# A change to a kernel

A Trainium2 kernel in raw Bass. Each change is traced through the code before it is run; then its result is given, and at the end why.

## The inputs

From the reference program:

~~~python
kernel_name = 'mk_prb_d1_jaxref_r8_dca872'
_drawn_inputs = setup_inputs
def setup_inputs(seed: int=0):
    np.random.seed(seed)
    _w = jnp.asarray
    def _L0_attn_setup():
        import jax, jax.numpy as jnp
        import numpy as np
        EMB = 128
        HEADS = 16
        HEAD_SIZE = EMB // HEADS
        B, T = (2, 256)
        key = jax.random.key(seed)
        k1, k2, k3 = jax.random.split(key, 3)
        x = jax.random.normal(k1, (B, T, EMB), dtype=jnp.float32)
        w_qkv = jax.random.normal(k2, (EMB, 3 * EMB), dtype=jnp.float32) * EMB ** (-0.5)
        w_proj = jax.random.normal(k3, (EMB, EMB), dtype=jnp.float32) * EMB ** (-0.5)
        b_proj = jnp.zeros((EMB,), dtype=jnp.float32)
        return {'x': x, 'w_qkv': w_qkv, 'w_proj': w_proj, 'b_proj': b_proj}
    _L0_attn_in = _L0_attn_setup()
    def _L0_ffn_setup():
        import jax, jax.numpy as jnp
        import numpy as np
        HIDDEN = 128
        INTER = 512
        N_EXPERTS = 8
        TOP_K = 2
        INIT_STD = 0.02
        key = jax.random.key(seed)
        ks = jax.random.split(key, 6)
        x = jax.random.normal(ks[0], (2, 128, HIDDEN), dtype=jnp.float32)
        Wg = jax.random.normal(ks[1], (N_EXPERTS, HIDDEN), dtype=jnp.float32) * INIT_STD
        W1 = jax.random.normal(ks[2], (N_EXPERTS, HIDDEN, INTER), dtype=jnp.float32) * INIT_STD
        b1 = jnp.zeros((N_EXPERTS, INTER), dtype=jnp.float32)
        W2 = jax.random.normal(ks[3], (N_EXPERTS, INTER, HIDDEN), dtype=jnp.float32) * INIT_STD
        b2 = jnp.zeros((N_EXPERTS, HIDDEN), dtype=jnp.float32)
        return {'x': x, 'Wg': Wg, 'W1': W1, 'b1': b1, 'W2': W2, 'b2': b2}
    _L0_ffn_in = _L0_ffn_setup()
    _d = {'L0_attn_x': _L0_attn_in['x'], 'L0_attn_w_qkv': _L0_attn_in['w_qkv'], 'L0_attn_w_proj': _L0_attn_in['w_proj'], 'L0_attn_b_proj': _L0_attn_in['b_proj'], 'L0_ffn_Wg': _L0_ffn_in['Wg'], 'L0_ffn_W1': _L0_ffn_in['W1'], 'L0_ffn_b1': _L0_ffn_in['b1'], 'L0_ffn_W2': _L0_ffn_in['W2'], 'L0_ffn_b2': _L0_ffn_in['b2']}
    _x0 = _d['L0_attn_x']
    _d['L0_attn_x'] = jax.random.normal(jax.random.fold_in(jax.random.key(seed), 1), (4, 1024, 128), dtype=_x0.dtype)
    del _x0
    return _d
def setup_inputs(seed=0):
    import zlib
    import numpy as np
    out = dict(_drawn_inputs(seed))
    spreads = {'L0_attn_b_proj': (0.0, 0.1), 'L0_ffn_b1': (0.0, 0.483), 'L0_ffn_b2': (0.0, 0.1)}
    factors = {}
    for name, (base, spread) in spreads.items():
        noise = np.random.default_rng([zlib.crc32(name.encode()), seed]).standard_normal(out[name].shape)
        drawn = base * np.exp(spread * noise) if base else spread * noise
        out[name] = jnp.asarray(drawn.astype(out[name].dtype))
    for name, factor in factors.items():
        out[name] = (out[name] * factor).astype(out[name].dtype)
    return out
~~~

## The kernel

This version passes the check below. Parts that the changes do not touch are left out, as marked.

~~~python
from contextlib import ExitStack
import concourse.bass as bass
import numpy as np
from concourse import mybir
F32 = mybir.dt.float32
F32R = mybir.dt.float32r
I32 = mybir.dt.int32
ACT = mybir.ActivationFunctionType
ALU = mybir.AluOpType
AX = mybir.AxisListType
B, T, C = 4, 1024, 128
TOK = B * T
P = 128
NT = TOK // P
TPB = T // P
H, D = 16, 8
HG = 4
G4 = H // HG
UNITS = B * G4
E, I = 8, 512
CH = I // P
W = 512
EPS = 1e-5
SCALE = float(D) ** -0.5
LOW = -3.0e38
MASKED = -1.0e30
BK = 256
TOPK = 2
NBLK = (TOPK * TOK - E) // BK + E
GB = 4
NGRP = (NBLK + GB - 1) // GB
SLOTS = NBLK * BK
THR = TOK // BK
VD = D + 1
VPAD = 32
K_ID, K_MASK, K_U, K_ONE = 0, P, 2 * P, 3 * P
K_RANK = 4 * P
K_THR = K_RANK + E
K_LOWER = K_THR + THR
K_BLK = K_LOWER + E * E
CONSTS = K_BLK + NGRP * GB
SUB = [(0, j, P * j, W - P * j) for j in range(4)] + [(1, j, W, W) for j in range(4)] + \
      [(1, j, P * j, T - P * j) for j in range(4, TPB)]
NS = len(SUB)
DIAG = [s for s, (c, j, q, n) in enumerate(SUB) if q == P * j]
MAXES = [(i, 0, P * (i + 1), True, 0) for i in range(4)] + \
        [x for i in range(4, TPB) for x in ((i, 0, W, False, 1), (i, W, P * (i + 1) - W, True, 0))]
NM = HG * len(MAXES)
HALF_M = HG * 4
FFN_UNIT = list(range(3, 3 + NGRP))
GROUP_OF = {u: f for f, u in enumerate(FFN_UNIT)}
GATHER_UNIT = FFN_UNIT[-1] + 1
VG_TILES = [list(range(t, min(t + 3, NT))) for t in range(0, NT, 3)]
def blocks_of(f):
    return range(GB * f, min(GB * f + GB, NBLK))
def setup_parts():
    parts = [("weights",), ("stats", 0), ("stats", 1), ("norm", 0), ("xt", 0), ("xt", 1)]
    parts += [("qk", 0, j, c) for c in range(2) for j in range(2)]
    parts += [("relay", n) for n in range(2)] + [("fetch",), ("clear",)]
    parts += [("norm", 1), ("xt", 2), ("stats", 2), ("xt", 3), ("norm", 2), ("stats", 3), ("xt", 4), ("xt", 5),
              ("norm", 3), ("xt", 6), ("xt", 7)]
    maxima = [("max", 0, m) for m in range(NM)]
    vg = [("vg", r) for r in range(len(VG_TILES))]
    for r, part in enumerate(vg):
        parts += maxima[2 * r:2 * r + 2] + [part]
    parts += [("rows", 0, 0), ("top_two",)]
    parts += maxima[22:30] + [("prefix",)] + maxima[30:34] + [("slots",)]
    parts += [("w1", e) for e in range(E)]
    parts += [("scatter", t) for t in range(NT)] + maxima[34:]
    return parts
def unit_parts(n):
    parts, f, nf = [], GROUP_OF.get(n), GROUP_OF.get(n + 1)
    quads = iter(range(NM // HG) if n + 1 < UNITS else ())
    def late_values():
        if n > 0:
            parts.extend([("values", n - 1, NS - 1), ("evacuate", n - 1, 1)])
    def maxima(quad):
        if quad == HALF_M // HG + 1:
            parts.append(("rows", n + 1, 0))
        return [("max", n + 1, HG * quad + h) for h in range(HG)]
    if n == 0:
        parts.append(("relay", 2))
    if n == 1:
        parts.append(("relay", 3))
    if n >= 2 and n + 2 < UNITS:
        parts.append(("relay", n + 2))
    if f is not None:
        for b in blocks_of(f):
            parts.append(("hidden", f, b))
            if b % GB == 1:
                late_values()
            if b % GB in (0, 2) and n + 1 < UNITS:
                parts.extend(maxima(next(quads)))
    if f is not None and f + 1 < NGRP:
        parts.append(("load_up", f + 1))
    for s in range(NS):
        quad = None if f is not None and s in (2, 4) else next(quads, None)
        if quad is None:
            parts.extend([("scores", n, s, 1), ("scores", n, s, 0)])
        else:
            m = maxima(quad)
            parts.extend([m[0], ("scores", n, s, 1), m[1], m[2], ("scores", n, s, 0), m[3]])
        if s == 0 and f is None:
            late_values()
        if s > 0:
            parts.append(("values", n, s - 1))
        if s == 0:
            parts.append(("rows", n, 1))
        if s == 2 and n > 0:
            parts.append(("turn", n - 1, 1))
        if s in (2, 4) and f is not None:
            parts.append(("down", f, s // 2 - 1))
        if s == 4:
            parts.append(("evacuate", n, 0))
            if n % G4 == 0 and n > 0:
                parts.append(("columns", n // G4 - 1, 1))
            if f is not None and f + 1 < NGRP:
                parts.append(("load_down", f + 1))
            if n == 2:
                parts.append(("reload",))
        if s == 6:
            parts.append(("turn", n, 0))
        if s in (5, 7) and (n == 6 or (n % G4 == 0 and n > G4)):
            parts.append(("project", 0 if n == 6 else n // G4 - 1, s // 2 - 2))
        if s in (4, 5, 6, 7) and n % G4 == 1 and n // G4 + 1 < B:
            parts.append(("qk", n // G4 + 1, s % 2, s // 2 - 2))
        if s == 9 and n % G4 == G4 - 1:
            parts.append(("columns", n // G4, 0))
        if s == 11 and n == UNITS - 1:
            parts.append(("project", B - 1, 0))
        if nf is not None and s == 5:
            parts.append(("load_rows", nf))
            if nf == 0:
                parts.extend([("load_up", 0), ("load_down", 0)])
        if nf is not None and s in (8, 10):
            parts.append(("rows_in", nf, s // 2 - 4))
        if GATHER_UNIT <= n <= GATHER_UNIT + 1:
            i = 2 * ((n - GATHER_UNIT) * NS + s)
            parts.extend(("gather", t) for t in range(i, min(i + 2, NT)))
        if n == UNITS - 1 and s in (2, 4, 6, 8):
            parts.append(("combine", s // 2 - 1))
            if s // 2 - 1 < B - 1:
                parts.append(("store", s // 2 - 1))
    return parts
def schedule():
    parts = setup_parts()
    for n in range(UNITS):
        parts += unit_parts(n)
    n = UNITS - 1
    parts += [("values", n, NS - 1), ("evacuate", n, 1), ("turn", n, 1),
              ("columns", B - 1, 1), ("project", B - 1, 1), ("store", B - 1)]
    return parts
SCHED = schedule()
FREES = {"xt": "D", "qk": "D", "vg": "A", "max": "D", "prefix": "D", "rows": "A", "turn": "D", "columns": "A",
         "project": "D", "rows_in": "D", "down": "D"}
AUX = [x for x in SCHED if x[0] in FREES]
AUXI = {x: i for i, x in enumerate(AUX)}
D_AFTER = {x: sum(FREES[y[0]] == "D" for y in AUX[:i + 1]) for i, x in enumerate(AUX)}
A_AFTER = {x: sum(FREES[y[0]] == "A" for y in AUX[:i + 1]) for i, x in enumerate(AUX)}
PAIRS = [x for x in SCHED if x[0] in ("scores", "hidden")]
PAIRI = {x: i for i, x in enumerate(PAIRS)}
HIGH = {x: i for i, x in enumerate(x for x in SCHED if x[0] in ("xt", "qk", "rows_in"))}
NORMS = {x: i for i, x in enumerate(x for x in SCHED if x[0] == "norm")}
STATS = {x: i for i, x in enumerate(x for x in SCHED if x[0] == "stats")}
XT = {x: i for i, x in enumerate(x for x in SCHED if x[0] == "xt")}
VALS = {x: i for i, x in enumerate(x for x in SCHED if x[0] == "values")}
EVAC = {x: i for i, x in enumerate(x for x in SCHED if x[0] == "evacuate")}
SELS = {x: i for i, x in enumerate(x for x in SCHED if x[0] == "scores" and x[2] in DIAG)}
TURNS = {x: i for i, x in enumerate(x for x in SCHED if x[0] == "turn")}
PROJ = {x: i for i, x in enumerate(x for x in SCHED if x[0] == "project")}
ROWS = {x: i for i, x in enumerate(x for x in SCHED if x[0] == "rows")}
RELAYS = [x for x in SCHED if x[0] == "relay"]
GATHERS = {x: i for i, x in enumerate(x for x in SCHED if x[0] == "gather")}
def wait(eng, sem, value):
    if value > 0:
        eng.wait_ge(sem, value)
def bcast(ap, n):
    return ap.unsqueeze(len(ap.shape)).to_broadcast([*ap.shape, n])
def mid(ap, n):
    return ap.unsqueeze(1).to_broadcast([ap.shape[0], n, ap.shape[1]])
def layer_kernel(nc, x, w_qkv, w_proj, b_proj, Wg, W1, b1, W2, b2, consts, out):
    ctx = ExitStack()
    with ctx:
        def sb(name, shape, dt=F32):
            return ctx.enter_context(nc.sbuf_tensor(name, shape, dt))
        def sem(name):
            return ctx.enter_context(nc.semaphore(name))
# ... lines 188 to 198 left out
        xn = sb("xn", [P, NT, C])
        xh, xl = sb("xh", [P, TOK], F32R), sb("xl", [P, TOK], F32R)
        stats = sb("stats", [P, NT, 6])
# ... lines 202 to 213 left out
        hid = sb("hid", [P, GB, CH, BK])
        w1b = [sb(f"w1b{i}", [P, 2, I], F32R) for i in range(GB)]
        w2b = [sb(f"w2b{i}", [P, CH, C]) for i in range(GB)]
        bias = [sb(f"bias{i}", [P, CH + C]) for i in range(GB)]
        xsin = sb("xsin", [P, 2 * GB, C])
        xsh, xsl = sb("xsh", [P, GB * BK], F32R), sb("xsl", [P, GB * BK], F32R)
        ysb = sb("ysb", [P, 2 * GB, C])
        r12 = sb("r12", [P, TOPK, NT])
        posi, eb = sb("posi", [P, TOPK, NT], I32), sb("eb", [1, NGRP * GB], I32)
        w1_in = hid[:, :, :, :].rearrange("p a b c -> p (a b c)").rearrange("p (e i) -> p e i", i=I)
        res = xn
        yg = [xh[:, :].bitcast(F32).rearrange("p (t c) -> p t c", c=C),
              xl[:, :].bitcast(F32).rearrange("p (t c) -> p t c", c=C)]
        tmp = probs[:, :, :, :].rearrange("p a b w -> p (a b w)")
        def gtile(i):
            return tmp[:, i * NT * E:(i + 1) * NT * E].rearrange("p (t e) -> p t e", e=E)
# ... lines 230 to 239 left out
        sc = [ctx.enter_context(nc.psum_tensor(f"sc{i}", [P, 2, W], F32)) for i in range(2)]
        aux = [ctx.enter_context(nc.psum_tensor(f"aux{i}", [P, W], F32)) for i in range(3)]
        ov = ctx.enter_context(nc.psum_tensor("ov", [P, W], F32))
        w1_scr = nc.dram_tensor("w1_scr", [E, P, 2 * I], F32, kind="Internal").ap()
        b_scr = nc.dram_tensor("b_scr", [E, P, CH + C], F32, kind="Internal").ap()
        xs = nc.dram_tensor("xs", [SLOTS, C], F32, kind="Internal").ap()
        ys = nc.dram_tensor("ys", [SLOTS, C], F32, kind="Internal").ap()
# ... lines 247 to 257 left out
        scattered, reloaded, based, gathered = sem("scattered"), [sem(f"reloaded{b}") for b in range(B)], sem("based"), [sem(f"gathered{b}") for b in range(B)]
        relayed = [sem(f"relayed{i}") for i in range(3)]
        aux_ready, aux_d, aux_a, high_done = sem("aux_ready"), sem("aux_d"), sem("aux_a"), sem("high_done")
        sc_ready, sc_done, sel_done, pv_done, ot_evac = sem("sc_ready"), sem("sc_done"), sem("sel_done"), sem("pv_done"), sem("ot_evac")
# ... lines 262 to 265 left out
        down_loaded, ys_stored = [sem(f"down_loaded{i}") for i in range(GB)], [sem(f"ys_stored{i}") for i in range(2)]
        comb1_done, comb2_done, stored = sem("comb1_done"), sem("comb2_done"), sem("stored")
        block = ctx.enter_context(nc.Block())
        def bank(part):
            return aux[AUXI[part] % 3]
        def pair(part):
            return sc[PAIRI[part] % 2]
        @block.sync
        def _(sp):
# ... lines 275 to 287 left out
            for part in SCHED:
                what = part[0]
                if what == "relay":
                    n = part[1]
                    i, rows = n % 3, slice(32 * (n % G4), 32 * (n % G4) + 32)
                    if n < 3:
                        sp.wait_ge(zeroed, 9)
                    else:
                        sp.wait_ge(sc_ready, PAIRI["scores", n - 3, NS - 1, 0] + 1)
                    if n % G4 == 0:
                        sp.wait_ge(aux_d, D_AFTER["qk", n // G4, 1, 1])
                    for r in range(3):
                        sp.dma_start(kT[i][r:P:4, :].bitcast(F32), (kqh, kql, kqh)[r][rows, 0, :].bitcast(F32)) \
# ... lines 301 to 345 left out
                elif what == "load_down":
                    f = part[1]
                    if f == 0:
                        sp.wait_ge(b_stored, 32)
                    for b in blocks_of(f):
                        if b >= GB:
                            sp.wait_ge(aux_d, D_AFTER["down", f - 1, b % GB // 2])
                        sp.dma_start(w2b[b % GB][:, :, :], W2[bass.ds(experts[b], 1)].rearrange("o (c p) h -> p (o c) h", p=P)) \
                            .then_inc(down_loaded[b % GB], 16)
                        sp.dma_start(bias[b % GB][:, :], b_scr[bass.ds(experts[b], 1)].rearrange("o p f -> p (o f)")) \
                            .then_inc(down_loaded[b % GB], 16)
                elif what == "down":
                    f, i = part[1:]
                    nb_ = len([b for b in blocks_of(f) if b % GB // 2 == i])
                    sp.wait_ge(aux_d, D_AFTER[part])
                    row = GB * BK * f + 2 * BK * i
                    sp.dma_start(ys[row:row + BK * nb_].rearrange("(t p) c -> p t c", p=P),
                                 ysb[:, GB * i:GB * i + 2 * nb_, :]).then_inc(ys_stored[i], 16)
                elif what == "store":
                    b = part[1]
# ... lines 366 to 372 left out
        def _(pool):
# ... lines 374 to 379 left out
            for part in SCHED:
# ... lines 381 to 400 left out
                    nc.gpsimd.tensor_tensor(w1b[e % GB][:, 1, :], w1_in[:, e, :], w1b[e % GB][:, 0, :].bitcast(F32),
                                            ALU.subtract).then_inc(w1l_done, 1)
                elif what == "scatter":
                    t = part[1]
                    if t == 0:
                        pool.wait_ge(slots_ready, 1)
                        pool.wait_ge(xn_ready, 2 * B)
                        pool.wait_ge(xs_zero, 16)
                    for k in range(TOPK):
                        nc.gpsimd.indirect_dma_start(
                            out=xs[:, :], out_offset=bass.IndirectOffsetOnAxis(ap=posi[:, k, t:t + 1], axis=0),
                            in_=xn[:, t, :], in_offset=None).then_inc(scattered, 16)
                elif what == "scores" and part[2] in DIAG:
                    s, half = part[2:]
                    pool.wait_ge(sc_done, PAIRI[part] + 1)
                    block_ = probs[:, s % 2, 2 * half:2 * half + 2, 0:P]
                    nc.gpsimd.affine_select(out=block_, in_=block_, compare_op=ALU.is_ge, fill=0.0, base=0,
                                            pattern=[[0, 2], [1, P]], channel_multiplier=-1).then_inc(sel_done, 1)
                elif what == "load_up":
                    f = part[1]
                    if f <= B:
                        b = f - 1
                        if b >= 0:
# ... lines 424 to 426 left out
                            for c in range(2):
                                dst = res[:, TPB * b + 4 * c:TPB * b + 4 * c + 4, :]
                                nc.gpsimd.tensor_tensor(dst, dst, mid(bp[:, :], 4), ALU.add).then_inc(based, 1)
                elif what == "gather":
                    t = part[1]
                    if t == 0:
                        for i in range(2):
                            pool.wait_ge(ys_stored[i], 16 * NGRP)
                        pool.wait_ge(aux_ready, AUXI["qk", B - 1, 1, 1] + 1)
                    for k in range(TOPK):
                        nc.gpsimd.indirect_dma_start(
                            out=yg[k][:, t, :], out_offset=None, in_=ys[:, :],
                            in_offset=bass.IndirectOffsetOnAxis(ap=posi[:, k, t:t + 1], axis=0)) \
                            .then_inc(gathered[t // TPB], 16)
        @block.scalar
        def _(act):
            act.dma_start(cst[:, :], consts).then_inc(c_loaded, 16)
            act.wait_ge(small_zero, 1)
            act.dma_start(small[0:32, :], b1.rearrange("e (c p) -> (e c) p", p=P)).then_inc(s_loaded, 16)
            act.dma_start(small[64:72, :], Wg).then_inc(s_loaded, 16)
            for part in SCHED:
                what = part[0]
# ... lines 449 to 481 left out
                elif what == "rows":
                    act.wait_ge(aux_ready, AUXI[part] + 1)
                    i = ROWS[part]
                    for c in range(2):
                        before = sum(1 for x, k in ROWS.items() if k < i and x[2] == c)
                        wait(act, rows_set[c], 16 * before)
                    nc.scalar.copy(mT[:, :].bitcast(F32R), bank(part)[:, 0:P]).then_inc(aux_a, 1)
                elif what == "scores":
                    n, s, half = part[1:]
                    cols = SUB[s][3]
                    if (n, s, half) == (0, 0, 1):
                        act.wait_ge(slots_ready, 1)
                    act.wait_ge(sc_ready, PAIRI[part] + 1)
                    if s >= 2:
                        act.wait_ge(pv_done, VALS["values", n, s - 2] + 1)
                    elif n > 0:
                        act.wait_ge(pv_done, VALS["values", n - 1, NS - 2 + s] + 1)
                    nc.scalar.activation(probs[:, s % 2, 2 * half:2 * half + 2, 0:cols], pair(part)[:, :, 0:cols],
                                         ACT.Exp).then_inc(sc_done, 1)
                elif what == "hidden":
                    f, b = part[1:]
                    act.wait_ge(sc_ready, PAIRI[part] + 1)
                    act.wait_ge(down_loaded[b % GB], 32 * (f + 1))
                    if f == 0:
                        act.wait_ge(w1l_done, E)
                    else:
                        act.wait_ge(aux_ready, AUXI["down", f - 1, b % GB // 2] + 1)
                    for ch in range(CH):
                        last_ = nc.scalar.activation(hid[:, b % GB, ch, :],
                                                     pair(part)[:, ch // 2, BK * (ch % 2):BK * (ch % 2) + BK],
                                                     ACT.Gelu, bias=bias[b % GB][:, ch:ch + 1])
                    last_.then_inc(sc_done, 1)
                elif what == "evacuate":
                    n, c = part[1:]
# ... lines 516 to 532 left out
        def _(pe):
            def aux_free(part):
                i = AUXI[part] - 3
                if i >= 0:
                    if FREES[AUX[i][0]] == "D":
                        pe.wait_ge(aux_d, D_AFTER[AUX[i]])
                    else:
                        pe.wait_ge(aux_a, A_AFTER[AUX[i]])
            def split_product(out_, wh_, wl_, mh, ml):
                nc.tensor.matmul(out_, wh_, mh, start=True, stop=False)
                nc.tensor.matmul(out_, wh_, ml, start=False, stop=False)
                return nc.tensor.matmul(out_, wl_, mh, start=False, stop=True)
            def split_tokens(dst, tok):
                nc.tensor.matmul(dst, xh[:, tok], wh[:, 2 * C:3 * C + E], start=True, stop=False)
                nc.tensor.matmul(dst, xh[:, tok], wl[:, 2 * C:3 * C + E], start=False, stop=False)
                return nc.tensor.matmul(dst, xl[:, tok], wh[:, 2 * C:3 * C + E], start=False, stop=True)
# ... lines 549 to 551 left out
            for part in SCHED:
# ... lines 553 to 561 left out
                elif what == "qk":
# ... lines 563 to 567 left out
                    split_product(bank(part)[:, :], wh[:, C * j:C * j + C], wl[:, C * j:C * j + C],
                                  xh[:, tok], xl[:, tok]).then_inc(aux_ready, 1)
                elif what == "vg":
                    for i, t in enumerate(VG_TILES[part[1]]):
                        tok = slice(P * t, P * t + P)
                        dst = bank(part)[:, (C + E) * i:(C + E) * (i + 1)]
                        if t == 0:
                            pe.wait_ge(aux_d, D_AFTER["xt", 7])
                        last_ = split_tokens(dst, tok)
                    last_.then_inc(aux_ready, 1)
                elif what == "max":
                    n, m = part[1:]
# ... lines 580 to 590 left out
                elif what == "prefix":
                    pe.wait_ge(cnt_ready, 1)
                    nc.tensor.matmul(bank(part)[:, 0:E], upper, cnt8, start=True, stop=True)
                    nc.tensor.matmul(bank(part)[:, E:2 * E], ones, cnt8, start=True, stop=True).then_inc(aux_ready, 1)
                elif what == "scores":
                    n, s, half = part[1:]
                    _, j, q, cols = SUB[s]
                    wait(pe, sc_done, PAIRI[part] - 1)
                    if half == 1 and s in (0, 4):
                        pe.wait_ge(rows_set[s // 4], 16 * (n + 1))
                    for h in (2 * half, 2 * half + 1):
                        rows = slice(32 * h, 32 * h + 32)
# ... lines 603 to 605 left out
                elif what == "values":
                    n, s = part[1:]
                    c, j, q, cols = SUB[s]
                    if j == 0 and ("evacuate", n - 1 + c, 1 - c) in EVAC:
                        pe.wait_ge(ot_evac, EVAC["evacuate", n - 1 + c, 1 - c] + 1)
                    if s in DIAG:
                        pe.wait_ge(sel_done, SELS["scores", n, s, 0] + 1)
                    else:
                        pe.wait_ge(sc_done, PAIRI["scores", n, s, 0] + 1)
                    for h in range(HG):
                        at = H * VD * (TPB * (n // G4) + j) + VD * (HG * (n % G4) + h)
                        last_ = nc.tensor.matmul(ov[32 * h:32 * h + 32, W - cols:W], v[:, at:at + 32],
# ... lines 618 to 649 left out
                elif what == "hidden":
# ... lines 651 to 655 left out
                    for ch in range(CH):
                        last_ = split_product(pair(part)[:, ch // 2, BK * (ch % 2):BK * (ch % 2) + BK],
                                              w1b[b % GB][:, 0, P * ch:P * ch + P], w1b[b % GB][:, 1, P * ch:P * ch + P],
                                              xsh[:, cols], xsl[:, cols])
                    last_.then_inc(sc_ready, 1)
                elif what == "down":
                    f, i = part[1:]
                    for b in [b for b in blocks_of(f) if b % GB // 2 == i]:
                        pe.wait_ge(sc_done, PAIRI["hidden", f, b] + 1)
                        pe.wait_ge(down_loaded[b % GB], 32 * (f + 1))
                        for u in range(BK // P):
                            t = 2 * (b % 2) + u
                            for ch in range(CH):
                                last_ = nc.tensor.matmul(bank(part)[:, P * t:P * t + P],
                                                         hid[:, b % GB, ch, P * u:P * u + P], w2b[b % GB][:, ch, :],
                                                         start=(ch == 0), stop=(ch == CH - 1))
                    last_.then_inc(aux_ready, 1)
        @block.vector
        def _(dve):
            links = [0]
            def link(ins):
                links[0] += 1
                ins.then_inc(chain, 1)
                dve.wait_ge(chain, links[0])
            def one_hot(dst, values_, top, rank):
                link(nc.vector.reduce_max(top, values_, axis=AX.X))
                link(nc.vector.tensor_tensor(eq, values_, bcast(top, E), ALU.is_equal))
                link(nc.vector.tensor_tensor(eq, eq, mid(rank8, NT), ALU.mult))
                link(nc.vector.reduce_max(rank, eq, axis=AX.X))
                link(nc.vector.tensor_tensor(dst, eq, bcast(rank, E), ALU.is_equal))
            def top_two():
                dve.wait_ge(aux_a, A_AFTER["vg", len(VG_TILES) - 1])
                nc.vector.memset(scan[0], 0.0)
                link(nc.vector.memset(scan[1], 0.0))
                one_hot(first1, logits, top1, c1)
                link(nc.vector.scalar_tensor_tensor(out=rest, in0=first1, scalar=LOW, in1=logits,
                                                    op0=ALU.mult, op1=ALU.add))
                one_hot(first2, rest, top2, c2)
                nc.vector.tensor_tensor(dlt, top2, top1, ALU.subtract).then_inc(dlt_ready, 1)
                sel = scan[0][:, 17:17 + NT, :]
                link(nc.vector.tensor_tensor(sel, first1, first2, ALU.add))
                nc.vector.reduce_sum(cnt8, sel.rearrange("p t e -> p e t"), axis=AX.X).then_inc(cnt_ready, 1)
            def slots():
# ... lines 699 to 724 left out
                nc.vector.tensor_tensor(r12[:, 1, :], ex, r12[:, 0, :], ALU.mult).then_inc(slots_ready, 1)
            def low_part(part, dst, high, cols):
                dve.wait_ge(high_done, HIGH[part] + 1)
                nc.vector.tensor_tensor(dst, bank(part)[:, 0:cols], high.bitcast(F32), ALU.subtract).then_inc(aux_d, 1)
            def negated_maxima(n, c):
                i = 2 * n + c
                dve.wait_ge(aux_d, D_AFTER["max", n, HALF_M - 1 if c == 0 else NM - 1])
                wait(dve, aux_ready, AUXI["rows", n, 0] + 1 if c else (AUXI["rows", n - 1, 1] + 1 if n else 0))
                nc.vector.reduce_max(mrow[:, :, :], maxes[:, 4 * c:4 * c + 4].rearrange("p t s h -> p t h s"),
                                     axis=AX.X).then_inc(mrow_done, 1)
                dve.wait_ge(mrow_done, i + 1)
                hi = mneg[:, :, 0, :].rearrange("p h t -> p t h")
                lo = mneg[:, :, 1, :].rearrange("p h t -> p t h")
                nc.vector.tensor_scalar(hi.bitcast(F32R), mrow[:, :, :], -1.0, None, ALU.mult).then_inc(negh_done, 1)
                dve.wait_ge(negh_done, i + 1)
                nc.vector.scalar_tensor_tensor(out=lo.bitcast(F32R), in0=mrow[:, :, :], scalar=-1.0, in1=hi,
                                               op0=ALU.mult, op1=ALU.subtract).then_inc(mneg_ready, 1)
            nc.vector.memset(maxes[:, :, :, :], LOW)
            for part in SCHED:
# ... lines 744 to 777 left out
                elif what == "max":
# ... lines 779 to 784 left out
                    else:
# ... lines 786 to 788 left out
                        nc.vector.tensor_tensor_reduce(out=junk[:, AUXI[part] % 3, :], in0=bank(part)[:, cols - P:cols],
                                                       in1=cmask, scale=1.0, scalar=LOW, op0=ALU.add, op1=ALU.max,
                                                       accum_out=maxes[:, i, 0, h:h + 1]).then_inc(aux_d, 1)
                    if m == HALF_M - 1:
                        negated_maxima(n, 0)
                    elif m == NM - 1:
                        negated_maxima(n, 1)
                elif what == "top_two":
                    top_two()
                elif what == "prefix":
                    dve.wait_ge(aux_ready, AUXI[part] + 1)
                    nc.vector.tensor_copy(cnts, bank(part)[:, 0:2 * E]).then_inc(aux_d, 1)
                elif what == "slots":
                    slots()
# ... lines 803 to 821 left out
                    cols = P * 2 * len([b for b in blocks_of(f) if b % GB // 2 == i])
                    low_part(part, xsl[:, W * i:W * i + cols], xsh[:, W * i:W * i + cols], cols)
                elif what == "down":
                    f, i = part[1:]
                    dve.wait_ge(aux_ready, AUXI[part] + 1)
                    wait(dve, ys_stored[i], 16 * f)
                    for b in [b for b in blocks_of(f) if b % GB // 2 == i]:
                        t = 2 * (b % 2)
                        last_ = nc.vector.tensor_tensor(
                            ysb[:, GB * i + t:GB * i + t + 2, :],
                            bank(part)[:, P * t:P * t + 2 * P].rearrange("p (t c) -> p t c", c=C),
                            mid(bias[b % GB][:, CH:CH + C], 2), ALU.add)
                    last_.then_inc(aux_d, 1)
                elif what == "combine":
                    b = part[1]
                    dve.wait_ge(gathered[b], 16 * TOPK * TPB)
                    if b < B - 1:
                        dve.wait_ge(aux_d, D_AFTER["project", b, 1])
                    else:
                        dve.wait_ge(based, 2 * B)
# ... lines 842 to 849 left out
_INS = ["L0_attn_x", "L0_attn_w_qkv", "L0_attn_w_proj", "L0_attn_b_proj", "L0_ffn_Wg", "L0_ffn_W1", "L0_ffn_b1",
        "L0_ffn_W2", "L0_ffn_b2"]
def shape_constants():
    c = np.zeros((P, CONSTS), np.float32)
    c[:, K_ID:K_ID + P] = np.eye(P)
    c[:, K_MASK:K_MASK + P] = np.triu(np.full((P, P), MASKED), 1)
    c[:, K_U:K_U + P] = np.triu(np.ones((P, P)), 1)
    c[:, K_ONE:K_ONE + P] = 1
    c[:, K_RANK:K_RANK + E] = np.arange(E, 0, -1)
    c[:, K_THR:K_THR + THR] = BK * np.arange(THR)
    c[:, K_LOWER:K_LOWER + E * E] = np.tril(np.ones((E, E)), -1).reshape(-1)
    c[:, K_BLK:K_BLK + NGRP * GB] = np.arange(NGRP * GB)
    return c
def kernel(**inputs):
# ... lines 864 to 867 left out
    for name in _INS:
        a = np.ascontiguousarray(inputs[name])
        arrays[f"in_{name}"] = a
        args.append(nc.dram_tensor(f"in_{name}", a.shape, mybir.dt.from_np(a.dtype), kind="ExternalInput").ap())
    arrays["shape_consts"] = shape_constants()
    args.append(nc.dram_tensor("shape_consts", (P, CONSTS), F32, kind="ExternalInput").ap())
    args.append(nc.dram_tensor("out_0", (B, T, C), F32, kind="ExternalOutput").ap())
# ... lines 875 to 878 left out
~~~

## The check

Each version is built for the chip and then run in the instruction-level simulator with its race detector on. The run must end, and the outputs must be finite and agree with the reference within bounds. A version can fail by a data race, a semaphore race, a deadlock, NaN or inf, wrong values, a read of memory that it has not written, or a refusal by the build. The simulator fills memory that was never written with NaN and refuses most reads of bytes that still belong to an earlier tile.

## Change 1, to the kernel above

~~~diff
--- before.py
+++ after.py
@@ -56,91 +56,109 @@
 def setup_parts():
     parts = [("weights",), ("stats", 0), ("stats", 1), ("norm", 0), ("xt", 0), ("xt", 1)]
     parts += [("qk", 0, j, c) for c in range(2) for j in range(2)]
-    parts += [("relay", n) for n in range(2)] + [("fetch",), ("clear",)]
-    parts += [("norm", 1), ("xt", 2), ("stats", 2), ("xt", 3), ("norm", 2), ("stats", 3), ("xt", 4), ("xt", 5),
-              ("norm", 3), ("xt", 6), ("xt", 7)]
-    maxima = [("max", 0, m) for m in range(NM)]
-    vg = [("vg", r) for r in range(len(VG_TILES))]
-    for r, part in enumerate(vg):
-        parts += maxima[2 * r:2 * r + 2] + [part]
-    parts += [("rows", 0, 0), ("top_two",)]
-    parts += maxima[22:30] + [("prefix",)] + maxima[30:34] + [("slots",)]
-    parts += [("w1", e) for e in range(E)]
-    parts += [("scatter", t) for t in range(NT)] + maxima[34:]
+    parts += [("relay", n) for n in range(2)] + [("clear",), ("fetch",), ("relay", 2)]
+    parts += [("norm", 1), ("xt", 2), ("stats", 2), ("xt", 3), ("vg", 0), ("norm", 2), ("stats", 3), ("xt", 4), ("vg", 1),
+              ("xt", 5), ("vg", 2), ("norm", 3), ("xt", 6), ("vg", 3), ("xt", 7)]
+    maxima = [("max", 0, m) for m in range(HALF_M)]
+    for r in range(4, len(VG_TILES)):
+        parts += maxima[2 * r - 8:2 * r - 6] + [("vg", r)]
+    parts += [("top_two",)] + maxima[14:] + [("negate", 0, 0), ("prefix",), ("rows", 0, 0), ("slots",)]
+    parts += [("w1", e) for e in range(E)] + [("scatter", t, 0) for t in range(4)]
+    return parts
+def row_phase(n, s, maxima):
+    low, high = [x for x in maxima if x[2] % HG < 2], [x for x in maxima if x[2] % HG >= 2]
+    first = [(low, 1), (high, 0)] if len(low) >= len(high) else [(high, 0), (low, 1)]
+    parts = []
+    for beside, half in first:
+        parts += beside[:1] + [("scores", n, s, half)] + beside[1:]
     return parts
 def unit_parts(n):
     parts, f, nf = [], GROUP_OF.get(n), GROUP_OF.get(n + 1)
-    quads = iter(range(NM // HG) if n + 1 < UNITS else ())
+    ahead = [("max", n + 1, m) for m in range(NM)] if n + 1 < UNITS else []
+    if n == 0:
+        ahead = [("max", 0, m) for m in range(HALF_M, NM)] + ahead
+    todo = list(ahead)
+    def take(count):
+        group, todo[:] = todo[:count], todo[count:]
+        return group
+    def after_maxima(group):
+        out = []
+        for x in group:
+            if x[2] == HALF_M - 1 or x[2] == NM - 1:
+                out.append(("negate", x[1], int(x[2] == NM - 1)))
+        return out
     def late_values():
         if n > 0:
             parts.extend([("values", n - 1, NS - 1), ("evacuate", n - 1, 1)])
-    def maxima(quad):
-        if quad == HALF_M // HG + 1:
-            parts.append(("rows", n + 1, 0))
-        return [("max", n + 1, HG * quad + h) for h in range(HG)]
-    if n == 0:
-        parts.append(("relay", 2))
-    if n == 1:
-        parts.append(("relay", 3))
-    if n >= 2 and n + 2 < UNITS:
+    if n >= 1 and n + 2 < UNITS:
         parts.append(("relay", n + 2))
     if f is not None:
         for b in blocks_of(f):
             parts.append(("hidden", f, b))
             if b % GB == 1:
                 late_values()
-            if b % GB in (0, 2) and n + 1 < UNITS:
-                parts.extend(maxima(next(quads)))
-    if f is not None and f + 1 < NGRP:
-        parts.append(("load_up", f + 1))
+            group = take(3)
+            parts.extend(group + after_maxima(group))
+        if f + 1 < NGRP:
+            parts.append(("load_up", f + 1))
+    subs = [(b, u) for b in blocks_of(f) for u in range(BK // P)] if f is not None else []
     for s in range(NS):
-        quad = None if f is not None and s in (2, 4) else next(quads, None)
-        if quad is None:
-            parts.extend([("scores", n, s, 1), ("scores", n, s, 0)])
-        else:
-            m = maxima(quad)
-            parts.extend([m[0], ("scores", n, s, 1), m[1], m[2], ("scores", n, s, 0), m[3]])
+        count = -(-len(todo) // (NS - s))
+        if n == 0:
+            count = 8 if s < 4 else 6
+        group = take(count)
+        parts.extend(row_phase(n, s, group[:4]))
+        parts.extend(group[4:] + after_maxima(group))
         if s == 0 and f is None:
             late_values()
         if s > 0:
             parts.append(("values", n, s - 1))
-        if s == 0:
+        if s == 0 and n > 0:
             parts.append(("rows", n, 1))
-        if s == 2 and n > 0:
+        if s == 3 and n == 0:
+            parts.append(("rows", 0, 1))
+        if s == 7 and n + 1 < UNITS:
+            parts.append(("rows", n + 1, 0))
+        if s == 1 and n > 0:
             parts.append(("turn", n - 1, 1))
-        if s in (2, 4) and f is not None:
-            parts.append(("down", f, s // 2 - 1))
+        if 2 <= s < 2 + len(subs):
+            parts.append(("down", f) + subs[s - 2])
+            if s - 2 in (3, len(subs) - 1):
+                parts.append(("store_rows", f, int(s - 2 > 3)))
         if s == 4:
             parts.append(("evacuate", n, 0))
-            if n % G4 == 0 and n > 0:
-                parts.append(("columns", n // G4 - 1, 1))
-            if f is not None and f + 1 < NGRP:
-                parts.append(("load_down", f + 1))
-            if n == 2:
-                parts.append(("reload",))
+        if s == 3 and n % G4 == 0 and n > 0:
+            parts.append(("columns", n // G4 - 1, 1))
         if s == 6:
             parts.append(("turn", n, 0))
         if s in (5, 7) and (n == 6 or (n % G4 == 0 and n > G4)):
             parts.append(("project", 0 if n == 6 else n // G4 - 1, s // 2 - 2))
-        if s in (4, 5, 6, 7) and n % G4 == 1 and n // G4 + 1 < B:
-            parts.append(("qk", n // G4 + 1, s % 2, s // 2 - 2))
-        if s == 9 and n % G4 == G4 - 1:
+        if s in (2, 3, 4, 5) and n % G4 == 1 and n // G4 + 1 < B:
+            parts.append(("qk", n // G4 + 1, s % 2, s // 2 - 1))
+        if s == 8 and n % G4 == G4 - 1:
             parts.append(("columns", n // G4, 0))
         if s == 11 and n == UNITS - 1:
             parts.append(("project", B - 1, 0))
-        if nf is not None and s == 5:
+        if s == 9 and f is not None and f + 1 < NGRP:
+            parts.append(("load_down", f + 1))
+        if nf is not None and s == 7:
             parts.append(("load_rows", nf))
             if nf == 0:
-                parts.extend([("load_up", 0), ("load_down", 0)])
-        if nf is not None and s in (8, 10):
-            parts.append(("rows_in", nf, s // 2 - 4))
-        if GATHER_UNIT <= n <= GATHER_UNIT + 1:
+                parts.extend([("reload",), ("load_up", 0), ("load_down", 0)])
+        if nf is not None and s in (10, 11):
+            parts.append(("rows_in", nf, s - 10))
+        if n < 2:
+            i = 4 + 30 * n + (5 * s + 1) // 2
+            for x in range(i, 4 + 30 * n + (5 * s + 6) // 2):
+                parts.append(("scatter", x, 0))
+        if n >= GATHER_UNIT:
             i = 2 * ((n - GATHER_UNIT) * NS + s)
-            parts.extend(("gather", t) for t in range(i, min(i + 2, NT)))
-        if n == UNITS - 1 and s in (2, 4, 6, 8):
-            parts.append(("combine", s // 2 - 1))
-            if s // 2 - 1 < B - 1:
-                parts.append(("store", s // 2 - 1))
+            parts.extend(("gather",) + divmod(x, TOPK) for x in range(i, min(i + 2, TOPK * NT)))
+        if n == UNITS - 1 and s in (0, 3, 6, 10):
+            b = (0, 3, 6, 10).index(s)
+            parts.append(("combine", b))
+            if b < B - 1:
+                parts.append(("store", b))
     return parts
 def schedule():
     parts = setup_parts()
@@ -149,7 +167,8 @@
     n = UNITS - 1
     parts += [("values", n, NS - 1), ("evacuate", n, 1), ("turn", n, 1),
               ("columns", B - 1, 1), ("project", B - 1, 1), ("store", B - 1)]
-    return parts
+    scatters = iter([(t, k) for t in range(NT) for k in range(TOPK)])
+    return [("scatter",) + next(scatters) if x[0] == "scatter" else x for x in parts]
 SCHED = schedule()
 FREES = {"xt": "D", "qk": "D", "vg": "A", "max": "D", "prefix": "D", "rows": "A", "turn": "D", "columns": "A",
          "project": "D", "rows_in": "D", "down": "D"}
@@ -170,7 +189,10 @@
 PROJ = {x: i for i, x in enumerate(x for x in SCHED if x[0] == "project")}
 ROWS = {x: i for i, x in enumerate(x for x in SCHED if x[0] == "rows")}
 RELAYS = [x for x in SCHED if x[0] == "relay"]
-GATHERS = {x: i for i, x in enumerate(x for x in SCHED if x[0] == "gather")}
+LAST_MAX = {(n, c): max(D_AFTER["max", n, m] for m in (range(HALF_M) if c == 0 else range(HALF_M, NM)))
+            for n in range(UNITS) for c in range(2)}
+def both(table, n, s):
+    return max(table["scores", n, s, half] for half in range(2)) + 1
 def wait(eng, sem, value):
     if value > 0:
         eng.wait_ge(sem, value)
@@ -293,7 +315,7 @@
                     if n < 3:
                         sp.wait_ge(zeroed, 9)
                     else:
-                        sp.wait_ge(sc_ready, PAIRI["scores", n - 3, NS - 1, 0] + 1)
+                        sp.wait_ge(sc_ready, both(PAIRI, n - 3, NS - 1))
                     if n % G4 == 0:
                         sp.wait_ge(aux_d, D_AFTER["qk", n // G4, 1, 1])
                     for r in range(3):
@@ -349,15 +371,16 @@
                         sp.wait_ge(b_stored, 32)
                     for b in blocks_of(f):
                         if b >= GB:
-                            sp.wait_ge(aux_d, D_AFTER["down", f - 1, b % GB // 2])
+                            sp.wait_ge(aux_d, D_AFTER["down", f - 1, b - GB, 1])
                         sp.dma_start(w2b[b % GB][:, :, :], W2[bass.ds(experts[b], 1)].rearrange("o (c p) h -> p (o c) h", p=P)) \
                             .then_inc(down_loaded[b % GB], 16)
                         sp.dma_start(bias[b % GB][:, :], b_scr[bass.ds(experts[b], 1)].rearrange("o p f -> p (o f)")) \
                             .then_inc(down_loaded[b % GB], 16)
-                elif what == "down":
+                elif what == "store_rows":
                     f, i = part[1:]
-                    nb_ = len([b for b in blocks_of(f) if b % GB // 2 == i])
-                    sp.wait_ge(aux_d, D_AFTER[part])
+                    mine = [b for b in blocks_of(f) if b % GB // 2 == i]
+                    nb_ = len(mine)
+                    sp.wait_ge(aux_d, D_AFTER["down", f, mine[-1], 1])
                     row = GB * BK * f + 2 * BK * i
                     sp.dma_start(ys[row:row + BK * nb_].rearrange("(t p) c -> p t c", p=P),
                                  ysb[:, GB * i:GB * i + 2 * nb_, :]).then_inc(ys_stored[i], 16)
@@ -401,15 +424,14 @@
                     nc.gpsimd.tensor_tensor(w1b[e % GB][:, 1, :], w1_in[:, e, :], w1b[e % GB][:, 0, :].bitcast(F32),
                                             ALU.subtract).then_inc(w1l_done, 1)
                 elif what == "scatter":
-                    t = part[1]
-                    if t == 0:
+                    t, k = part[1:]
+                    if (t, k) == (0, 0):
                         pool.wait_ge(slots_ready, 1)
                         pool.wait_ge(xn_ready, 2 * B)
                         pool.wait_ge(xs_zero, 16)
-                    for k in range(TOPK):
-                        nc.gpsimd.indirect_dma_start(
-                            out=xs[:, :], out_offset=bass.IndirectOffsetOnAxis(ap=posi[:, k, t:t + 1], axis=0),
-                            in_=xn[:, t, :], in_offset=None).then_inc(scattered, 16)
+                    nc.gpsimd.indirect_dma_start(
+                        out=xs[:, :], out_offset=bass.IndirectOffsetOnAxis(ap=posi[:, k, t:t + 1], axis=0),
+                        in_=xn[:, t, :], in_offset=None).then_inc(scattered, 16)
                 elif what == "scores" and part[2] in DIAG:
                     s, half = part[2:]
                     pool.wait_ge(sc_done, PAIRI[part] + 1)
@@ -428,16 +450,15 @@
                                 dst = res[:, TPB * b + 4 * c:TPB * b + 4 * c + 4, :]
                                 nc.gpsimd.tensor_tensor(dst, dst, mid(bp[:, :], 4), ALU.add).then_inc(based, 1)
                 elif what == "gather":
-                    t = part[1]
-                    if t == 0:
+                    t, k = part[1:]
+                    if (t, k) == (0, 0):
                         for i in range(2):
                             pool.wait_ge(ys_stored[i], 16 * NGRP)
                         pool.wait_ge(aux_ready, AUXI["qk", B - 1, 1, 1] + 1)
-                    for k in range(TOPK):
-                        nc.gpsimd.indirect_dma_start(
-                            out=yg[k][:, t, :], out_offset=None, in_=ys[:, :],
-                            in_offset=bass.IndirectOffsetOnAxis(ap=posi[:, k, t:t + 1], axis=0)) \
-                            .then_inc(gathered[t // TPB], 16)
+                    nc.gpsimd.indirect_dma_start(
+                        out=yg[k][:, t, :], out_offset=None, in_=ys[:, :],
+                        in_offset=bass.IndirectOffsetOnAxis(ap=posi[:, k, t:t + 1], axis=0)) \
+                        .then_inc(gathered[t // TPB], 16)
         @block.scalar
         def _(act):
             act.dma_start(cst[:, :], consts).then_inc(c_loaded, 16)
@@ -489,7 +510,7 @@
                 elif what == "scores":
                     n, s, half = part[1:]
                     cols = SUB[s][3]
-                    if (n, s, half) == (0, 0, 1):
+                    if (n, s) == (0, 0):
                         act.wait_ge(slots_ready, 1)
                     act.wait_ge(sc_ready, PAIRI[part] + 1)
                     if s >= 2:
@@ -505,7 +526,7 @@
                     if f == 0:
                         act.wait_ge(w1l_done, E)
                     else:
-                        act.wait_ge(aux_ready, AUXI["down", f - 1, b % GB // 2] + 1)
+                        act.wait_ge(aux_ready, AUXI["down", f - 1, b - GB, 1] + 1)
                     for ch in range(CH):
                         last_ = nc.scalar.activation(hid[:, b % GB, ch, :],
                                                      pair(part)[:, ch // 2, BK * (ch % 2):BK * (ch % 2) + BK],
@@ -596,7 +617,7 @@
                     n, s, half = part[1:]
                     _, j, q, cols = SUB[s]
                     wait(pe, sc_done, PAIRI[part] - 1)
-                    if half == 1 and s in (0, 4):
+                    if s in (0, 4):
                         pe.wait_ge(rows_set[s // 4], 16 * (n + 1))
                     for h in (2 * half, 2 * half + 1):
                         rows = slice(32 * h, 32 * h + 32)
@@ -609,9 +630,9 @@
                     if j == 0 and ("evacuate", n - 1 + c, 1 - c) in EVAC:
                         pe.wait_ge(ot_evac, EVAC["evacuate", n - 1 + c, 1 - c] + 1)
                     if s in DIAG:
-                        pe.wait_ge(sel_done, SELS["scores", n, s, 0] + 1)
+                        pe.wait_ge(sel_done, both(SELS, n, s))
                     else:
-                        pe.wait_ge(sc_done, PAIRI["scores", n, s, 0] + 1)
+                        pe.wait_ge(sc_done, both(PAIRI, n, s))
                     for h in range(HG):
                         at = H * VD * (TPB * (n // G4) + j) + VD * (HG * (n % G4) + h)
                         last_ = nc.tensor.matmul(ov[32 * h:32 * h + 32, W - cols:W], v[:, at:at + 32],
@@ -659,16 +680,12 @@
                                               xsh[:, cols], xsl[:, cols])
                     last_.then_inc(sc_ready, 1)
                 elif what == "down":
-                    f, i = part[1:]
-                    for b in [b for b in blocks_of(f) if b % GB // 2 == i]:
-                        pe.wait_ge(sc_done, PAIRI["hidden", f, b] + 1)
-                        pe.wait_ge(down_loaded[b % GB], 32 * (f + 1))
-                        for u in range(BK // P):
-                            t = 2 * (b % 2) + u
-                            for ch in range(CH):
-                                last_ = nc.tensor.matmul(bank(part)[:, P * t:P * t + P],
-                                                         hid[:, b % GB, ch, P * u:P * u + P], w2b[b % GB][:, ch, :],
-                                                         start=(ch == 0), stop=(ch == CH - 1))
+                    f, b, u = part[1:]
+                    pe.wait_ge(sc_done, PAIRI["hidden", f, b] + 1)
+                    pe.wait_ge(down_loaded[b % GB], 32 * (f + 1))
+                    for ch in range(CH):
+                        last_ = nc.tensor.matmul(bank(part)[:, 0:C], hid[:, b % GB, ch, P * u:P * u + P],
+                                                 w2b[b % GB][:, ch, :], start=(ch == 0), stop=(ch == CH - 1))
                     last_.then_inc(aux_ready, 1)
         @block.vector
         def _(dve):
@@ -728,7 +745,7 @@
                 nc.vector.tensor_tensor(dst, bank(part)[:, 0:cols], high.bitcast(F32), ALU.subtract).then_inc(aux_d, 1)
             def negated_maxima(n, c):
                 i = 2 * n + c
-                dve.wait_ge(aux_d, D_AFTER["max", n, HALF_M - 1 if c == 0 else NM - 1])
+                dve.wait_ge(aux_d, LAST_MAX[n, c])
                 wait(dve, aux_ready, AUXI["rows", n, 0] + 1 if c else (AUXI["rows", n - 1, 1] + 1 if n else 0))
                 nc.vector.reduce_max(mrow[:, :, :], maxes[:, 4 * c:4 * c + 4].rearrange("p t s h -> p t h s"),
                                      axis=AX.X).then_inc(mrow_done, 1)
@@ -789,10 +806,8 @@
                         nc.vector.tensor_tensor_reduce(out=junk[:, AUXI[part] % 3, :], in0=bank(part)[:, cols - P:cols],
                                                        in1=cmask, scale=1.0, scalar=LOW, op0=ALU.add, op1=ALU.max,
                                                        accum_out=maxes[:, i, 0, h:h + 1]).then_inc(aux_d, 1)
-                    if m == HALF_M - 1:
-                        negated_maxima(n, 0)
-                    elif m == NM - 1:
-                        negated_maxima(n, 1)
+                elif what == "negate":
+                    negated_maxima(*part[1:])
                 elif what == "top_two":
                     top_two()
                 elif what == "prefix":
@@ -822,16 +837,11 @@
                     cols = P * 2 * len([b for b in blocks_of(f) if b % GB // 2 == i])
                     low_part(part, xsl[:, W * i:W * i + cols], xsh[:, W * i:W * i + cols], cols)
                 elif what == "down":
-                    f, i = part[1:]
+                    f, b, u = part[1:]
                     dve.wait_ge(aux_ready, AUXI[part] + 1)
-                    wait(dve, ys_stored[i], 16 * f)
-                    for b in [b for b in blocks_of(f) if b % GB // 2 == i]:
-                        t = 2 * (b % 2)
-                        last_ = nc.vector.tensor_tensor(
-                            ysb[:, GB * i + t:GB * i + t + 2, :],
-                            bank(part)[:, P * t:P * t + 2 * P].rearrange("p (t c) -> p t c", c=C),
-                            mid(bias[b % GB][:, CH:CH + C], 2), ALU.add)
-                    last_.then_inc(aux_d, 1)
+                    wait(dve, ys_stored[b % GB // 2], 16 * f)
+                    nc.vector.tensor_tensor(ysb[:, 2 * (b % GB) + u, :], bank(part)[:, 0:C], bias[b % GB][:, CH:CH + C],
+                                            ALU.add).then_inc(aux_d, 1)
                 elif what == "combine":
                     b = part[1]
                     dve.wait_ge(gathered[b], 16 * TOPK * TPB)
~~~

### Trace

1. The diff, hunk by hunk.
- `setup_parts`: `relay 2` and `clear`/`fetch` move. `vg 0..3` go in between the `xt` parts, and `vg 4..10` are paired with maxima. `negate` and `rows 0 0` are placed after the maxima. Four scatters stay here. Touches the three `aux` banks, `xh`/`xl`, `mT`, `kT[2]`.
- `row_phase`/`unit_parts`: maxima spread in new counts, score halves in either order, `down` split per (block, half block), `store_rows` new, `reload`, `load_down`, `columns`, `qk`, `scatter`, `gather`, `combine` moved.
- `schedule`: scatter entries renumbered to (t, k).
- Tables: `LAST_MAX` and `both`; `GATHERS` dropped.
- Sync queue: the `relay` wait through `both`, the `load_down` wait on `("down", f-1, b-GB, 1)`, and `store_rows`.
- Pool queue: one indirect DMA per scatter or gather part.
- Scalar: the `slots_ready` wait for both halves of (0, 0), and a new `down` key in `hidden`.
- Tensor: `rows_set` wait on either half, `both` in `values`, one 128-column product per `down`.
- Vector: `negate`, the `LAST_MAX` wait, `down` into `ysb[:, 2 * (b % GB) + u, :]`.

2. Constants. TOK=4096, NT=32, NBLK=8184//256+8=39, NGRP=10, groups in units 3..12, GATHER_UNIT=13, UNITS=16, NM=48, HALF_M=16. VG_TILES has 11 entries, the first `[0, 1, 2]`. `xt` has parts 0..7.

3. The start of the new AUX order: `xt0, xt1, qk, qk, qk, qk, xt2, xt3, vg0, xt4, vg1, xt5, vg2, xt6, vg3, xt7`. Indices 0..15. `vg` frees with "A", all others here with "D". D_AFTER: xt0=1, xt1=2, the four qk 3..6, xt2=7, xt3=8, xt4=9, xt5=10, xt6=11, xt7=12.

4. Bank reuse at `vg0`: index 8, so `aux_free` looks at index 5, the last qk, with D_AFTER 6. By then the tensor queue has issued xt2 and xt3, and vector needs nothing later to reach 6. That wait is satisfiable.

5. Does `vg0` have another wait? The tensor block has
`for i, t in enumerate(VG_TILES[part[1]]):` then `if t == 0:` `pe.wait_ge(aux_d, D_AFTER["xt", 7])`.
No hunk of the diff touches this. VG_TILES[0] holds t=0, so the wait stands in `vg0`, and its value is now 12. In the earlier order all of xt0..xt7 preceded `vg0` on the tensor queue, so the value was reachable.

6. What can bring `aux_d` to 12? Increments come from the vector engine, one for each "D" part in SCHED order. After xt3 the count is 8. The next "D" part is xt4, which is a transpose into `bank(part)` by the tensor engine. On the vector side, `low_part` waits `high_done >= HIGH[part] + 1`. HIGH runs xt0, xt1, four qk, xt2, xt3, xt4, so xt4 needs 9. The `xt` branches on tensor, scalar and vector are in the left-out lines, but FREES, HIGH and `low_part` show that the high part is first produced from the bank that the tensor engine fills.

7. The tensor engine takes the parts in SCHED order from one instruction stream. It stands at `vg0` waiting for 12 and has not issued xt4, xt5, xt6 or xt7. `aux_ready` stays at 8, scalar cannot form the high half of xt4, `high_done` stays at 8, vector cannot do xt4, and `aux_d` stays at 8. Four increments are missing, and all depend on instructions behind the wait. Could a "D" part that needs no tensor work come first? None is listed between xt3 and xt4: `norm 2`, `stats 3` are not in FREES, and vector is in order in any case. The wait can never be met: a cycle.

8. Does anything fail earlier? Table construction: `setup_parts` takes maxima 0..13 beside vg 4..10 (r=10 gives `maxima[12:14]`), then `maxima[14:]`, so all 16 are present. Unit 0 takes 32+48=80 maxima, 8·4+6·8=80. `LAST_MAX` finds all its keys.

9. Scatters: 4 in setup. Unit 0 runs x from 4 to 33 ((5·0+1)//2=0 to (5·11+6)//2=30), unit 1 from 34 to 63. The total is 64 = NT·TOPK, so `next(scatters)` is never exhausted. Gathers: unit 13 takes 0..23, unit 14 takes 24..47, unit 15 takes 48..63 by s=7. `combine 3` at s=10 follows them, and `combine 2` at s=6 needs only 0..47. These close.

10. `down`: for a group of 4 blocks, 8 entries at s=2..9, with `store_rows` 0 after entry 3 and 1 after entry 7. Group 9 has blocks 36..38, 6 entries, `store_rows` 1 after entry 5. The vector write goes to `ysb` rows 2·(b%4)+u, 0..7, matching `GB * i` in the store. `load_down` is placed at s=9 after the last `down`. Bank use is 128 columns of one bank, a legal product. This closes.

11. `relay 2` in setup: unit 2, rows 64..95, n//G4=0. The sync queue already waited for `D_AFTER["qk", 0, 1, 1]` in `relay 0`, and that is value 6, before the stall. `zeroed` 9 is the same wait as for relays 0 and 1. No new cycle here. Whether `clear` and `fetch` depend on their order lies in left-out lines.

12. `reload` now follows `load_rows` on the sync queue; the waits of both are left out. This lies in unit 2, far past the stall in setup, so it cannot be met first.

13. Before the stall, the executed parts include weights, stats, norm 0 and 1, `clear`, `fetch`, xt0..xt3, four qk and relays, in nearly the old order. No printed line shows an unordered access among them.

14. Ranking. The wait in `vg0` is certain on every schedule and is reached a few parts into setup. The `reload` question is only possible and comes later. The forecast is a hang: the tensor engine waits for `aux_d` 12 while the count can reach only 8.

Verdict before the run: it deadlocks (chance of passing: 2 in 100).

### Result

The version deadlocked.

~~~text
DeadlockException: Deadlock detected!
simulate(): machine quiescent with 33 timeline(s) still parked — deadlock:
  core 0 I-1393: parked on SemWait { wait: SyncWait { sync_type: semaphore, id: 122, ant_name: Some("w1h_done"), wait_mode: sem_ge_imm, wait_value: Some(1), wait_reg: None }, receive_overhead_ns: 35 }
  core 0 I-2348: parked on SemWait { wait: SyncWait { sync_type: semaphore, id: 143, ant_name: Some("aux_ready"), wait_mode: sem_ge_imm, wait_value: Some(9), wait_reg: None }, receive_overhead_ns: 4 }
  core 0 I-4208: parked on SemWait { wait: SyncWait { sync_type: semaphore, id: 144, ant_name: Some("aux_d"), wait_mode: sem_ge_imm, wait_value: Some(12), wait_reg: None }, receive_overhead_ns: 29 }
[cut]
~~~

## Trying a fix

Steps 5 to 7 found it: I-4208's `aux_d` 12 is `vg 0`'s wait for xt7, and I-2348's `aux_ready` 9 is `AUXI` 8 plus one, `vg 0` itself. The message is cut. The fix gives each four-tile boundary its own `xt` wait, because this one served the later `vg` parts too.

~~~diff
--- before.py
+++ after.py
@@ -593,6 +593,6 @@
                         tok = slice(P * t, P * t + P)
                         dst = bank(part)[:, (C + E) * i:(C + E) * (i + 1)]
-                        if t == 0:
-                            pe.wait_ge(aux_d, D_AFTER["xt", 7])
+                        if t % 4 == 0:
+                            pe.wait_ge(aux_d, D_AFTER["xt", t // 4])
                         last_ = split_tokens(dst, tok)
                     last_.then_inc(aux_ready, 1)
~~~

Tiles 0, 4, 8 and so on wait for xt0, xt1, xt2 onward, each issued ahead of its reader; `vg 3` needs only xt2. The mapping rests on eight `xt` parts over 32 tiles, likely four consecutive tiles each. The printed order of maxima, `negate`, `rows`, `down` and `gather` closes. The remaining risk is a left-out wait keyed to score half 0, or the moved `clear`, `fetch` and `reload`, which the first fault may have hidden. Chance of passing: 77 in 100.

The patched version passed the check.

The run confirms that the deadlock is gone and that the race detector and the value check accept the schedule; the patched version was not run on a chip. The patch cures the fault: the changed wait names only the `xt` part of the tile about to be read, and the interleaving stays. That four consecutive tiles belong to each `xt` part was inferred, since those branches are left out. The printed lines show no other place to mend.

## Why change 1 failed

The rule comes from the code: no wait may need an increment that depends on an instruction behind it in the same stream. The original kept every `xt` part before `vg 0`, so one wait for the last of them served all eleven `vg` parts. A chip would hang too; the Trainium skill's page on debugging hangs names unsatisfiable semaphore waits as a cause. The deadlocked version was not run on a chip.

The trace in hindsight. The forecast was right. Steps 5 to 7 decided it. Recounted and right: 80 maxima in unit 0, 64 scatters, 64 gathers, eight or six `down` parts per group. Step 6 inferred the `xt` branches from `FREES`, `HIGH` and `low_part`, since those branches are left out; the message agrees. Steps 11 and 12 left the order of `clear` and `fetch` and the waits of `reload` open. The patched version keeps both placements and passes, which settles them for the simulator only.

To carry over. When parts of a static schedule are moved ahead of others, recompute every wait still keyed to a fixed later part, and check that the increments it needs do not depend on work behind it on the waiting engine.
